# A change to a kernel

A Trainium2 kernel in raw Bass. Each change is traced through the code before it is run; then its result is given, and at the end why.

## The inputs

From the reference program:

~~~python
kernel_name = 'mk_flamingo_gated_d1_seqx_r4_f23f47'
~~~

The reference program's inputs, by name, type and shape:

~~~text
x: float32 [32, 112, 256]
ctx_1024: float32 [32, 375, 256]
g_xattn: float32 [1]
g_ffn: float32 [1]
L0_xattn_Wq: float32 [256, 256]
L0_xattn_bq: float32 [256]
L0_xattn_Wk: float32 [256, 256]
L0_xattn_bk: float32 [256]
L0_xattn_Wv: float32 [256, 256]
L0_xattn_bv: float32 [256]
L0_xattn_Wo: float32 [256, 256]
L0_xattn_bo: float32 [256]
L0_ffn_r1_w: float32 [128, 262]
L0_ffn_r1_b: float32 [128]
L0_ffn_r2_w: float32 [32, 128]
L0_ffn_w_up: float32 [32, 1024, 256]
L0_ffn_w_down: float32 [32, 256, 512]
L0_ffn_a_up: float32 [16, 256, 256]
L0_ffn_a_down: float32 [16, 256, 128]
~~~

## The kernel

This version passes the check below. Parts that the changes do not touch are left out, as marked.

~~~python
from contextlib import ExitStack
import numpy as np
import concourse.bass as bass
from concourse import mybir
F32 = mybir.dt.float32
BF16 = mybir.dt.bfloat16
I32 = mybir.dt.int32
ALU = mybir.AluOpType
ACT = mybir.ActivationFunctionType
X = mybir.AxisListType.X
NB, T, C = 32, 112, 256
NH, DH = 16, 16
WINDOW = 128
assert T <= WINDOW
GB = 4
NG = NB // GB
NT = GB * T
HU = 4
NU = NH // HU
GU = GB * NU
VE = DH + 1
NE, NGRP, INTER, AINTER = 32, 16, 512, 128
HID = 128
NST = 6
TOKENS = NB * T
CAP = int(1.25 * TOKENS / NE)
HC = CAP // 2
ROW = C + NE + 1
BIG = float(1 << 20)
NCH, CHB = 4, NB // 4
DIGITS, DBITS, ROUNDS, CANDS = 3, 10, 5, 3
ABOVE = float(2 << DBITS)
KE = INTER // 128
KD = KE + 1
WE_COLS = 2 * 2 * INTER + KE * C
WA_COLS = 2 * 2 * AINTER + C
SCALE = 0.05
TAB = {}
_at = 0
for _name, _n in (("ident", 128), ("cos", T), ("sin", T), ("causal", T), ("lower", T), ("rev", NE),
                  ("slot0", NE), ("parity", 2), ("chunk", 128)):
    TAB[_name] = slice(_at, _at + _n)
    _at += _n
TAB_COLS = _at
def table():
    t = np.zeros((128, TAB_COLS), np.float32)
    t[:, TAB["ident"]] = np.eye(128)
    half = DH // 2
    freq = (1.0 / 10000.0 ** (np.arange(half, dtype=np.float32) / half)).astype(np.float32)
    ang = np.arange(T, dtype=np.float32)[None, :] * freq[:, None]
    row = np.arange(128)
    t[:, TAB["cos"]] = np.cos(ang)[row % half]
    t[:, TAB["sin"]] = np.sin(ang)[row % half] * np.where(row % DH < half, -1.0, 1.0)[:, None]
    q = np.arange(T)
    t[:T, TAB["causal"]] = np.where(q[None, :] > q[:, None], -1e30, 0.0)
    t[:T, TAB["lower"]] = q[:, None] < q[None, :]
    t[:, TAB["rev"]] = NE - np.arange(NE)
    t[:, TAB["slot0"]] = CAP * np.arange(NE) + BIG
    t[:, TAB["parity"]] = (row[:, None] // DH) % 2 == np.arange(2)[None, :]
    t[:, TAB["chunk"]] = (row[:, None] % NE) == (row[None, :] % NE)
    return t
def search_table():
    cols = 1 + CANDS
    sign = np.array([1, 1, 1, -1], np.float32)
    steps = [4 ** (ROUNDS - 1 - r) for r in range(ROUNDS)] + [0]
    above = [sign * np.array([0] + [j * s - 0.5 for j in range(1, cols)]) for s in steps]
    t = np.zeros((128, (2 * ROUNDS + 3) * cols), np.float32)
    for r in range(ROUNDS):
        t[:, r * 2 * cols:(r * 2 + 1) * cols] = sign * steps[r]
        t[:, (r * 2 + 1) * cols:(r * 2 + 2) * cols] = above[r + 1]
    t[:, -3 * cols:-2 * cols] = sign + above[0]
# ... lines 72 to 74 left out
def wait(eng, sem, value):
    if not (isinstance(value, int) and value <= 0):
        eng.wait_ge(sem, value)
class Plain:
    def __init__(self, sem):
        self.sem = sem
    def __call__(self, eng):
        eng.sem_inc(self.sem, 1)
class Chain:
    def __init__(self, eng, sem):
        self.eng, self.sem, self.base, self.n = eng, sem, 0, 0
    def __call__(self, ins, then=None):
        self.n += 1
        ins.then_inc(self.sem, 1)
        self.eng.wait_ge(self.sem, self.base + self.n)
        if then:
            then(self.eng)
    def enter(self, trip, per_trip):
        self.outer = self.base + self.n
        self.base, self.n, self.per_trip = self.outer + trip * per_trip, 0, per_trip
    def leave(self, trips):
        assert self.n == self.per_trip, (self.sem, self.n, self.per_trip)
        self.base, self.n = self.outer + trips * self.per_trip, 0
FRONT = [(0, "K", 0), (2, "K", 1), (3, "V", 0), (5, "X", 0), (6, "X", 1), (7, "Q", 0), (8, "Q", 1), (13, "V", 1)]
OUT = sorted([(NU * b + 8, "A", b) for b in range(GB)] + [(NU * b + 9, "O", b) for b in range(GB)])
ROUTE = [(GU + 10, "T", 0), (GU + 11, "T", 1), (GU + 14, "S", 0), (GU + 15, "H", 0)]
KINDS = (FRONT, OUT, ROUTE)
FIRST = (0, 0, 1)
STEPS = GU
TURN, WEIGH, ATT = 2, 3, 3
ROTATE = (1, 5, 8, 10)
LN1_STATS, LN1_APPLY = 0, 3
GELU, GELU_TAIL, SHIFTED = 0, 5, (5, 7)
LOGITS = {2: (0,), 3: (1,), 4: (2, 3), 6: (4, 5)}
CHOOSE = {9: (0, 1), 10: (2,), 11: (3,), 12: (4, 5), 13: (6,), 14: (7,), 15: (8, 9)}
LN2_APPLY, XF_STATS = 7, {9: ("mean",), 11: ("zeros0",), 12: ("zeros1",), 13: ("min", "max")}
def at_step(s, lag, front, own, prev):
    found = []
    for kind, items in enumerate(KINDS):
        for n, (when, what, j) in enumerate(items):
            when += lag
            if kind == 0:
                assert when < STEPS
                hit, back = front and when == s, -1
            else:
                hit, back = (own and when == s, 0) if when < STEPS else (prev and when - STEPS == s, 1)
            if hit:
                found.append((kind, back, what, j, n))
    return found
def unit_at(s, lag, own, prev):
    u = s - lag
    return [(0, u)] if u >= 0 and own and u < GU else [(1, u + GU)] if u < 0 and prev else []
BS, BT, BO, BM = (0, 1), (2, 3), 4, (5, 6, 7)
POOL_LINKS, DVE_LINKS = 22, 38
def signal(eng, ins, sem, value):
    ins.then_inc(sem, 1)
    eng.wait_ge(sem, value)
def build(nc, d):
    ctx = ExitStack()
    with ctx:
        program(nc, d, ctx)
def program(nc, d, ctx):
    def sb(name, shape, dt=F32):
        return ctx.enter_context(nc.sbuf_tensor(name, shape, dt))
    def sem(name):
        return ctx.enter_context(nc.semaphore(name))
    tab = sb("tab", [128, TAB_COLS])
    ident = tab[:, TAB["ident"]]
    xf_all = sb("xf_all", [T, NB, ROW])
    hpre = sb("hpre", [HID, TOKENS])
    we = [[sb(f"we{s}{j}", [128, WE_COLS]) for j in range(2)] for s in range(2)]
# ... lines 146 to 148 left out
    banks = [ctx.enter_context(nc.psum_tensor(f"bank{i}", [128, 512], F32)) for i in range(8)]
    ARENA = 25440
    arena = sb("arena", [128, ARENA])
    used = [0]
    def take(parts, shape, dt=F32):
        n = int(np.prod(shape))
        words = n if dt in (F32, I32) else (n + 1) // 2
        a = arena[:, used[0]:used[0] + words]
        used[0] += words
        assert used[0] <= ARENA, used[0]
        a = a if dt == F32 else a.bitcast(dt)
        names = "abcd"[:len(shape)]
        if len(shape) > 1:
            a = a.rearrange(f"p ({' '.join(names)}) -> p {' '.join(names)}", **dict(zip(names, shape)))
        return a[0:parts]
    wq, wk, wv = (take(128, [2, C]) for _ in range(3))
    ctxt = [take(128, [2, NT]) for _ in range(2)]
    xin = take(T, [GB, C])
    xn = take(T, [GB, C])
    xnt = take(128, [2, NT])
    proj = [take(128, [NT]) for _ in range(2)]
    prot = [take(128, [NT]) for _ in range(2)]
    assert NG % 2 == 0
    qt = [take(128, [2, NT])]
    kt = [take(128, [2, NT])]
    free_early = used[0]
    qt.append(take(128, [2, NT]))
    kt.append(take(128, [2, NT]))
    wo = take(128, [2, C])
    bqk = take(128, [4])
# ... lines 179 to 186 left out
    kz = [take(128, [2, 8, T]) for _ in range(2)]
    vx = [take(T, [GB, NH, VE]) for _ in range(2)]
    nmx = [take(T, [HU]) for _ in range(2)]
    pr = [take(T, [HU, T]) for _ in range(2)]
# ... lines 191 to 196 left out
    st = take(T, [GB, NST])
    xft = we[1][0][:, 0:2 * NT].rearrange("p (c t) -> p c t", c=2)
    stt = we[1][0][0:NST, 2 * NT:3 * NT]
    pcos = [we[1][1][:, i * NT:(i + 1) * NT] for i in range(2)]
    spj = [we[1][0][0:T, 3 * NT + i * C:3 * NT + (i + 1) * C] for i in range(2)]
    used[0] = 0
    prb, w0, w1, h1, h2 = (take(T, [NB, NE]) for _ in range(5))
    sc = take(T, [CHB, NCH, NE])
    sc_flat = sc.rearrange("p j c e -> p (j c e)")
    col = [take(T, [NB]) for _ in range(8)]
    assert used[0] <= free_early
    w2 = take(T, [NB, NE])
    se = take(128, [CHB * T])
    F16 = mybir.dt.float16
# ... lines 211 to 221 left out
    thd, thr, cgt = take(NE, [NE]), take(T, [NE]), take(T, [NE])
    ge = take(T, [2, NE, NB], BF16)
    inc = take(T, [2, NE, NB], BF16)
    fresh = take(T, [2, NE, NB], BF16)
    lowb, onesb = take(T, [T], BF16), take(T, [T], BF16)
    ones = take(128, [T])
    dest = take(T, [2, NB], I32)
    used[0] = 0
    xr = [take(HC, [2, ROW]) for _ in range(4)]
# ... lines 231 to 240 left out
    s_fo = sem("filling_out")
    s_setup, s_gate = sem("vector_setup"), sem("gates_ready")
    s_xin = sem("x_in")
    s_ctx = [sem("ctx_in0"), sem("ctx_in1")]
# ... lines 245 to 249 left out
    s_s, s_mx, s_exp, s_ptr = sem("scores_ready"), sem("max_ready"), sem("exp_ready"), sem("probs_turned")
    s_pte = [sem("prt_even"), sem("prt_odd")]
    s_pv, s_att, s_attt, s_x1 = (sem(n) for n in ("pv_done", "att_ready", "attt_ready", "x1_ready"))
    s_ln2, s_rs2, s_mv3, s_st, s_xout, s_xfc = (sem(n) for n in (
        "ln2_stats", "rstd2", "xf_stats", "stats_ready", "x1_stored", "xf_kept"))
    s_mean = sem("xf_mean")
    s_xft, s_ln2a = sem("xft_ready"), sem("xf_ready")
    s_zeros = sem("zeros_ready")
    s_dve, s_act, s_pool = sem("vector_chain"), sem("scalar_chain"), sem("pool_chain")
    x_rows = d["x"].rearrange("(n p) c -> p n c", p=T)
    o_rows = d["out"][0:TOKENS, :].rearrange("(n p) c -> p n c", p=T)
    block = ctx.enter_context(nc.Block())
    plain = Plain(sem("waits_carried"))
    GV = {}
    for s, per in ((s_mv1, 1), (s_rs1, 1), (s_xn, 1), (s_xb, 1), (s_xnt, 2), (s_proj, 4), (s_rot, 4),
                   (s_rope, 4), (s_kz, 4 * GB), (s_v, 2), (s_s, GU), (s_mx, GU), (s_exp, GU), (s_ptr, GU),
                   (s_pte[0], GU // 2), (s_pte[1], GU // 2), (s_pv, GU), (s_att, GB),
                   (s_attt, GB), (s_x1, GB), (s_ln2, 1), (s_ln2a, 1), (s_mean, 1), (s_rs2, 1), (s_mv3, 1), (s_st, 1),
                   (s_xft, 3), (s_xout, 16), (s_xfc, 16)):
        GV[s] = per * NG
    GV[s_xfc] += 1
    for kind in range(3):
        GV[s_m[kind]] = NG * len(KINDS[kind])
        GV[s_mf[kind]] = FIRST[kind] + NG * len(KINDS[kind])
    def attention_done(eng):
        for s, v in GV.items():
            eng.wait_ge(s, v)
    def groups(eng_fori, body, chain=None, per_trip=0):
        body(-1, 1, True, False, False)
        body(0, 0, True, True, False)
        with eng_fori(0, (NG - 2) // 2) as i:
            if chain:
                chain.enter(i, per_trip)
            body(2 * i + 1, 1, True, True, True, i + 2)
            body(2 * i + 2, 0, True, True, True, i + 2)
            if chain:
                chain.leave((NG - 2) // 2)
        body(NG - 1, 1, False, True, True)
        body(NG, 0, False, False, True)
    w_sem = [sem("experts_in0"), sem("experts_in1")]
    s_pair = sem("pair_done")
    s_xs, s_xr = sem("rows_dispatched"), [sem(f"xr_in{i}") for i in range(4)]
    s_added = sem("rows_added")
    def load_pair(p, slot):
        for j in range(2):
            nc.sync.dma_start(we[slot][j][:], d["w_experts"][2 * p + j]).then_inc(w_sem[slot], 16)
        nc.sync.dma_start(wa[slot][:], d["w_adapters"][p]).then_inc(w_sem[slot], 16)
    s_h, s_lg, s_sub, s_e = sem("gelu_ready"), sem("logits_ready"), sem("logits_shifted"), sem("exp_of_logits")
    s_dig, s_ones, s_scr, s_set = sem("digits_in"), sem("ones_ready"), sem("scores_by_token"), sem("scores_turned")
    s_cnt, s_tot, s_thd, s_thr = sem("chunk_counts"), sem("totals"), sem("thresholds"), sem("thresholds_spread")
    s_ge, s_inc, s_slot, s_dest = sem("compared"), sem("prefix_ready"), sem("slots_counted"), sem("destinations")
    s_cand, s_cmp = sem("candidates"), sem("scores_to_compare")
    EARLY = (NG - 2) * GB
    LATE = slice(EARLY, NB)
    def gelu(g):
        h = hpre[:, g * NT:(g + 1) * NT]
        nc.scalar.activation(h, h, ACT.Gelu).then_inc(s_h, 1)
    def routing_scalar(act):
        def shifted_exp(rows, count):
            act.wait_ge(s_sub, count)
            nc.scalar.activation(w0[:, rows, :], w0[:, rows, :], ACT.Exp).then_inc(s_e, 1)
        attention_done(act)
        gelu(NG - 1)
        shifted_exp(LATE, 3)
        act.wait_ge(s_set, 1)
        nc.scalar.copy(se[:, 0:GB * T], banks[2][:, 0:GB * T])
        nc.scalar.copy(se[:, GB * T:], banks[3][:, 0:GB * T]).then_inc(s_set, 1)
        for k in range(DIGITS):
            with nc.scalar.Fori(0, ROUNDS) as r:
                act.wait_ge(s_cand, (ROUNDS + 1) * k + r + 1)
                nc.scalar.activation(junk[2], live[k], ACT.Sign, bias=cand[:, 3:4],
                                     accum_out=cnt[:, 2:3]).then_inc(s_cnt, 1)
    def logits(pe, rows, bank, start=0):
        for b in range(rows.start, rows.stop):
            pe.wait_ge(s_h, b // GB + 1)
            at = start + (b - rows.start) * NE
            last = nc.tensor.matmul(banks[bank][0:T, at:at + NE], hpre[:, b * T:(b + 1) * T], r2t[:],
                                    start=True, stop=True)
        last.then_inc(s_lg, 1)
    def routing_tensor(pe):
        attention_done(pe)
        logits(pe, LATE, BS[0])
        pe.wait_ge(s_scr, 1)
        for j in range(CHB):
            last = nc.tensor.transpose(banks[2 + j // GB][:, (j % GB) * T:(j % GB + 1) * T],
                                       sc_flat[:, j * 128:(j + 1) * 128], ident[0:T, 0:T])
        last.then_inc(s_set, 1)
        with nc.tensor.Fori(0, DIGITS * ROUNDS) as r:
            pe.wait_ge(s_cnt, 2 * r + 2)
            nc.tensor.matmul(banks[4][:, 0:CANDS], tab[:, TAB["chunk"]], cnt, start=True, stop=True).then_inc(s_tot, 1)
        pe.wait_ge(s_thd, 1)
        nc.tensor.matmul(banks[5][0:T, 0:NE], ones[0:NE], thd, start=True, stop=True).then_inc(s_thr, 1)
        part_of = lambda a, w, q: a[:, w, :, q * 16:(q + 1) * 16].rearrange("p e b -> p b e")
        pe.wait_ge(s_ge, 1)
        pe.wait_ge(s_inc, 1)
        for w in range(2):
            for q in range(2):
                out = banks[2 * w + q][0:T, :]
                nc.tensor.matmul(out, lowb, part_of(ge, w, q), start=True, stop=False)
                nc.tensor.matmul(out, onesb, part_of(inc, w, q), start=False, stop=True)
        nc.tensor.matmul(banks[6][0:T, 0:NE], onesb, inc[:, 0, :, NB - 1], start=True, stop=True).then_inc(s_slot, 1)
    over_b = lambda a, n: a.unsqueeze(1).to_broadcast([T, n, NE])
    over_e = lambda a: a.unsqueeze(2).to_broadcast([T, a.shape[1], NE])
    def shift_logits(dve, link, rows, bank, count):
        n = rows.stop - rows.start
        dve.wait_ge(s_lg, count)
        lg = banks[bank][0:T, 0:n * NE].rearrange("p (b e) -> p b e", e=NE)
        link(nc.vector.tensor_reduce(col[0][:, rows], lg, X, ALU.max))
        link(nc.vector.tensor_tensor(w0[:, rows, :], lg, over_e(col[0][:, rows]), ALU.subtract))
        dve.sem_inc(s_sub, 1)
    def choose(dve, link, rows, part, count):
        n = rows.stop - rows.start
        c = [a[:, rows] for a in col]
        p, u, v = (a[:, rows, :] for a in (prb, w0, w1))
        rev = over_b(tab[0:T, TAB["rev"]], n)
        values, top, hit = (p, c[4], h1[:, rows, :]) if part < 5 else (u, c[5], h2[:, rows, :])
        if part == 0:
# ... lines 367 to 387 left out
    def weights(link):
        c, u, v = col, w0, w1
        link(nc.vector.tensor_tensor(c[6], c[4], c[5], ALU.add))
        link(nc.vector.reciprocal(c[7], c[6]))
        link(nc.vector.tensor_scalar(c[7], c[7], gates[0:T, 2:3], None, ALU.mult))
        nc.vector.tensor_tensor(c[4], c[4], c[7], ALU.mult)
        link(nc.vector.tensor_tensor(c[5], c[5], c[7], ALU.mult))
        nc.vector.tensor_tensor(u, h1, over_e(c[4]), ALU.mult)
        link(nc.vector.tensor_tensor(v, h2, over_e(c[5]), ALU.mult))
        link(nc.vector.tensor_tensor(xf_all[:, :, C:C + NE], u, v, ALU.add))
    def routing_vector(dve, link):
        attention_done(dve)
        nc.vector.memset(ones, 1.0).then_inc(s_ones, 1)
        nc.vector.memset(onesb, 1.0).then_inc(s_ones, 1)
        nc.vector.tensor_scalar(lowb, tab[0:T, TAB["lower"]], -1.0, None, ALU.add).then_inc(s_ones, 1)
        link(nc.vector.memset(fresh, 1.0))
        link(nc.vector.memset(fresh[:, :, :, 0], 0.0))
        shift_logits(dve, link, LATE, BS[0], EARLY // GB + 1)
        for part in range(10):
            choose(dve, link, LATE, part, 2)
# ... lines 408 to 498 left out
    LAST = NE - 4
    def experts_sync(sp):
        def load_rows(e, slot):
            nc.sync.dma_start(xr[slot], d["slots"][e]).then_inc(s_xr[slot], 16)
        sp.wait_ge(s_xs, 16 * 2 * NB)
        for e in range(4):
            load_rows(e, e)
# ... lines 506 to 512 left out
    def experts_pool(pool, link):
# ... lines 514 to 523 left out
        for b in range(NB):
            if b % CHB == 0:
                pool.wait_ge(s_dest, b // CHB + 1)
            for k in range(2):
                nc.gpsimd.indirect_dma_start(slots, bass.IndirectOffsetOnAxis(ap=dest[:, k, b:b + 1], axis=0),
                                             xf_all[:, b, :], None, bounds_check=NE * CAP - 1,
                                             oob_is_err=False).then_inc(s_xs, 16)
        def expert(e, j):
            pool.wait_ge(s_yr, e + 1)
            wait(pool, s_added, 32 * e)
            plain(pool)
            for h in range(2):
                nc.gpsimd.indirect_dma_start(d["out"], bass.IndirectOffsetOnAxis(
                    ap=xr[j][:, h, ROW - 1:ROW].bitcast(I32), axis=0), yr[j % 2][:, h, :], None,
                    compute_op=ALU.add).then_inc(s_added, 16)
# ... lines 539 to 544 left out
    def experts_scalar(act):
        def rows_turned(e, j):
            act.wait_ge(s_xrt, e + 1)
            nc.scalar.copy(xet[j % 2].rearrange("p c t -> p (c t)"), banks[4][:, 0:2 * CAP]).then_inc(s_xet, 1)
        def expert(e, j, last):
            for k in range(KD):
                n, m = KD * e + k, KD * j + k
                act.wait_ge(s_up, n + 1)
                wait(act, s_gs, n - 1)
                nc.scalar.activation(th[m % 2], banks[m % 4][:, 0:CAP], ACT.Tanh, scale=0.5).then_inc(s_th, 1)
            if not last:
                rows_turned(e + 1, (j + 1) % 4)
            act.wait_ge(s_yt, e + 1)
            wait(act, s_yw, e - 1)
            nc.scalar.copy(yt[j % 2][:, 0, :], banks[5][:, 0:CAP])
            nc.scalar.copy(yt[j % 2][:, 1, :], banks[6][:, 0:CAP]).then_inc(s_yts, 1)
# ... lines 561 to 568 left out
    def experts_vector(dve, link):
        def turned(e, j):
            dve.wait_ge(s_yw, e + 1)
            wait(dve, s_added, 32 * (e - 1))
            for h in range(2):
                last = nc.vector.tensor_scalar(yr[j % 2][:, h, :], banks[7][0:HC, h * C:(h + 1) * C],
                                               xr[j][:, h, bass.ds(C + e, 1)], None, ALU.mult)
            last.then_inc(s_yr, 1)
        def expert(e, j, first):
            for k in range(KD):
                if k == 1 and not first:
                    turned(e - 1, (j - 1) % 4)
                n, m = KD * e + k, KD * j + k
# ... lines 582 to 599 left out
    def experts_tensor(pe):
        def turn_rows(e, j, loads):
            pe.wait_ge(s_xr[j], 16 * loads)
            wait(pe, s_xet, e)
            for c in range(2):
                for h in range(2):
                    last = nc.tensor.transpose(banks[4][:, c * CAP + h * HC:c * CAP + (h + 1) * HC],
                                               xr[j][:, h, c * 128:(c + 1) * 128], ident[0:HC, 0:HC])
            last.then_inc(s_xrt, 1)
        def up(e, j, k):
            n, m = KD * e + k, KD * j + k
            wait(pe, s_hh, n - 3)
            w, width, at = (we[j // 2][j % 2], INTER, k * 128) if k < KE else (wa[j // 2], AINTER, 0)
            for part in range(2):
                for c in range(2):
                    col0 = c * 2 * width + part * width + at
                    last = nc.tensor.matmul(banks[m % 4][:, part * CAP:(part + 1) * CAP], w[:, col0:col0 + 128],
                                            xet[j % 2][:, c, :], start=(c == 0), stop=(c == 1))
            last.then_inc(s_up, 1)
        def down(e, j, k):
            pe.wait_ge(s_hh, KD * e + k + 1)
            if k == 0:
                wait(pe, s_yts, e)
            w, col0 = (we[j // 2][j % 2], 4 * INTER + k * C) if k < KE else (wa[j // 2], 4 * AINTER)
            for o in range(2):
                last = nc.tensor.matmul(banks[5 + o][:, 0:CAP], w[:, col0 + o * 128:col0 + (o + 1) * 128],
                                        hh[j % 2][:, k, :], start=(k == 0), stop=(k == KD - 1))
            if k == KD - 1:
                last.then_inc(s_yt, 1)
        def turn_back(e, j):
            pe.wait_ge(s_yts, e + 1)
            wait(pe, s_yr, e)
            for h in range(2):
                for o in range(2):
                    last = nc.tensor.transpose(banks[7][0:HC, h * C + o * 128:h * C + (o + 1) * 128],
                                               yt[j % 2][:, o, h * HC:(h + 1) * HC], ident)
            last.then_inc(s_yw, 1)
        def four(i, loads, first, last_four):
            for j in range(4):
                e = 4 * i + j
                if j % 2 == 0:
                    pe.wait_ge(w_sem[j // 2], 48 * loads)
                pe.wait_ge(s_xet, e + 1)
                for k in range(KD):
                    up(e, j, k)
                    if k == 0 and not (first and j == 0):
                        turn_back(e - 1, (j - 1) % 4)
                    if k >= 2:
                        down(e, j, k - 2)
                if j < 3:
                    turn_rows(e + 1, j + 1, loads)
                elif not last_four:
                    turn_rows(e + 1, 0, loads + 1)
                down(e, j, KD - 2)
                down(e, j, KD - 1)
                if j % 2 == 1:
                    pe.wait_ge(s_yt, e + 1)
                    pe.sem_inc(s_pair, 1)
        turn_rows(0, 0, 1)
        four(0, 1, True, False)
        with nc.tensor.Fori(1, NE // 4 - 1) as i:
            four(i, i + 1, False, False)
        four(NE // 4 - 1, NE // 4, False, True)
        turn_back(NE - 1, 3)
    @block.sync
    def _(sp):
        nc.sync.dma_start(ctxt[0], d["ctx"][0]).then_inc(s_ctx[0], 16)
        nc.sync.dma_start(wk, d["wk"]).then_inc(s_first, 16)
        nc.sync.dma_start(gates[:, 0:2], d["gates"].partition_broadcast(128)).then_inc(s_gl, 16)
        nc.sync.dma_start(bqk, d["bqk"]).then_inc(s_first, 16)
        nc.sync.dma_start(xin, x_rows[:, 0:GB, :]).then_inc(s_xin, 16)
        nc.sync.dma_start(tab[:], d["table"]).then_inc(s_tab, 16)
        nc.sync.dma_start(gbo, d["bo"].partition_broadcast(T)).then_inc(s_first, 16)
        nc.sync.dma_start(bvb, d["bv"].partition_broadcast(T)).then_inc(s_const, 16)
        for dst, name in ((wv, "wv"), (wq, "wq"), (wo, "wo"), (r1t, "r1t"), (r1s, "r1s"), (r1b, "r1b"),
                          (r2t[:], "r2t")):
            nc.sync.dma_start(dst, d[name]).then_inc(s_const, 16)
        def fill_slots():
            sp.wait_ge(s_filled, 2)
            with nc.sync.Fori(0, NE) as e:
                nc.sync.dma_start(d["slots"][e], fill).then_inc(s_fo, 16)
            nc.sync.dma_start(d["out"][TOKENS:TOKENS + CAP, :].rearrange("(s p) c -> p s c", p=HC),
                              zero).then_inc(s_fo, 16)
        def group(g, par, front, own, prev, _=1):
            if front and own:
                wait(sp, s_v, 2 * g)
                plain(sp)
                wait(sp, s_proj, 4 * g)
                plain(sp)
                nc.sync.dma_start(ctxt[1 - par], d["ctx"][g + 1]).then_inc(s_ctx[1 - par], 16)
                wait(sp, s_xn, g + 1)
                plain(sp)
                wait(sp, s_xb, g + 1)
                plain(sp)
                nc.sync.dma_start(xin, x_rows[:, bass.ds(GB * (g + 1), GB), :]).then_inc(s_xin, 16)
                if not prev:
                    fill_slots()
                    load_pair(0, 0)
            if prev:
                wait(sp, s_x1, GB * g)
                plain(sp)
                nc.sync.dma_start(o_rows[:, bass.ds(GB * (g - 1), GB), :], x1[1 - par]).then_inc(s_xout, 16)
            if prev:
                wait(sp, s_ln2a, g)
                plain(sp)
# ... lines 705 to 712 left out
    def _(pool):
        link = Chain(pool, s_pool)
        link(nc.gpsimd.memset(hpre[0:HC, 0:2 * ROW + 2 * C], 0.0))
        nc.gpsimd.iota(fill[:, :, ROW - 1].bitcast(I32), pattern=[[HC, 2]], base=TOKENS,
                       channel_multiplier=1).then_inc(s_filled, 1)
        nc.gpsimd.iota(xf_all[:, :, ROW - 1].bitcast(I32), pattern=[[T, NB]], base=0,
                       channel_multiplier=1).then_inc(s_filled, 1)
        nc.gpsimd.memset(half_pow[:, 0:4], -0.5)
        link(nc.gpsimd.memset(half_pow[:, 4:8], 0.5))
        def ln1_rstd(n):
            wait(pool, s_mv1, n + 1)
            plain(pool)
            link(nc.gpsimd.tensor_scalar(tmp4, mv1[:, :, 1], 1e-5, None, ALU.add))
            signal(pool, nc.gpsimd.tensor_tensor(rs1, tmp4, half_pow[:, 0:4], ALU.pow), s_rs1, n + 1)
        def add_bias(n, par):
            wait(pool, s_xin, 16 * (n + 1))
            pool.wait_ge(s_gate, 2)
            wait(pool, s_ln2a, n - 1)
            wait(pool, s_xout, 16 * (n - 1))
            signal(pool, nc.gpsimd.tensor_tensor(x1[par], xin, gbo.unsqueeze(1).to_broadcast([T, GB, C]),
                                                 ALU.add), s_xb, n + 1)
        def rope(n, par, z):
            wait(pool, s_rot, 4 * n + z + 1)
            link(nc.gpsimd.tensor_tensor(prot[z % 2].rearrange("p (b t) -> p b t", b=GB),
                                         prot[z % 2].rearrange("p (b t) -> p b t", b=GB),
                                         tab[:, TAB["sin"]].unsqueeze(1).to_broadcast([128, GB, T]), ALU.mult))
            if z < 2:
                wait(pool, s_kz, 4 * GB * (n - 1))
                dst = kt[par][:, z, :]
            else:
                wait(pool, s_s, GU * (n - 1))
                dst = qt[par][:, z - 2, :]
            signal(pool, nc.gpsimd.tensor_tensor(dst, pcos[z % 2], prot[z % 2], ALU.add), s_rope, 4 * n + z + 1)
        def spread(n, par, b):
            if b == 0:
                wait(pool, s_rope, 4 * n + 2)
            wait(pool, s_s, GU * n + NU * (b - 1))
            for r in range(4):
                rows = slice(32 * r, 32 * r + 32)
                signal(pool, nc.gpsimd.tensor_tensor(
                    kz[b % 2][rows, :, 2 * r:2 * r + 2, :],
                    kt[par][rows, :, b * T:(b + 1) * T].unsqueeze(2).to_broadcast([32, 2, 2, T]),
                    tab[rows, TAB["parity"]].unsqueeze(1).unsqueeze(3).to_broadcast([32, 2, 2, T]),
                    ALU.mult), s_kz, 4 * (GB * n + b) + r + 1)
        def ln2_rstd(r):
            wait(pool, s_ln2, r + 1)
            plain(pool)
            link(nc.gpsimd.tensor_scalar(tmp4, mv2[:, :, 1], 1e-5, None, ALU.add))
            signal(pool, nc.gpsimd.tensor_tensor(rs2, tmp4, half_pow[:, 0:4], ALU.pow), s_rs2, r + 1)
        def router_stats(r):
            wait(pool, s_mean, r + 1)
            plain(pool)
            link(nc.gpsimd.tensor_scalar(tmp4, mv3[:, :, 1], float(C) / (C - 1), None, ALU.mult))
            link(nc.gpsimd.tensor_tensor(st[:, :, 1], tmp4, half_pow[:, 4:8], ALU.pow))
            link(nc.gpsimd.tensor_tensor(tmp4, mv3[:, :, 0], mv3[:, :, 0], ALU.mult))
            link(nc.gpsimd.tensor_tensor(tmp4, tmp4, mv3[:, :, 1], ALU.add), plain)
            link(nc.gpsimd.tensor_scalar(tmp4, tmp4, float(C), None, ALU.mult))
            signal(pool, nc.gpsimd.tensor_tensor(st[:, :, 4], tmp4, half_pow[:, 4:8], ALU.pow), s_st, r + 1)
        def group(g, par, front, own, prev, _=1):
            if own:
                spread(g, par, 1)
            if front:
                ln1_rstd(g + 1)
                rope(g + 1, 1 - par, 0)
            if own:
                spread(g, par, 2)
            if front:
                rope(g + 1, 1 - par, 1)
            if prev:
                ln2_rstd(g - 1)
            if front:
                rope(g + 1, 1 - par, 2)
            if own:
                spread(g, par, 3)
            if prev:
                router_stats(g - 1)
            if front:
                rope(g + 1, 1 - par, 3)
                if not own:
                    spread(g + 1, 1 - par, 0)
                add_bias(g + 1, 1 - par)
                if own:
                    spread(g + 1, 1 - par, 0)
        for i in range(2):
            nc.gpsimd.memset(kz[i], 0.0).then_inc(s_zeros, 1)
        pool.wait_ge(s_zeros, 2)
        pool.wait_ge(s_tab, 16)
        groups(nc.gpsimd.Fori, group, link, POOL_LINKS)
        experts_pool(pool, link)
    @block.scalar
    def _(act):
        act.wait_ge(s_gl, 16)
        nc.scalar.activation(gates[:, 0:2], gates[:, 0:2], ACT.Tanh).then_inc(s_gate, 1)
        act.wait_ge(s_gate, 3)
        def item(q, par, kind, what, j, n):
            src = banks[BM[kind]]
            wait(act, s_m[kind], len(KINDS[kind]) * q + n + 1)
            if what == "X":
                if j == 0:
                    wait(act, s_proj, 4 * q)
                nc.scalar.copy(xnt[:, :, 2 * j * T:2 * (j + 1) * T],
                               src[:, 0:4 * T].rearrange("p (c t) -> p c t", c=2)).then_inc(s_xnt, 1)
                act.wait_ge(s_xnt, 2 * q + j + 1)
                act.sem_inc(s_mf[kind], 1)
            elif what in "KQ":
                z = j + (2 if what == "Q" else 0)
                wait(act, s_rot, 4 * q + z - 1)
                nc.scalar.activation(proj[z % 2], src[:, 0:NT], ACT.Identity, bias=bqk[:, z:z + 1],
                                     scale=1.0 if z < 2 else DH ** -0.5).then_inc(s_proj, 1)
                act.wait_ge(s_proj, 4 * q + z + 1)
                act.sem_inc(s_mf[kind], 1)
            elif what == "T":
                nc.scalar.copy(xft[:, :, 2 * j * T:2 * (j + 1) * T],
                               src[:, 0:4 * T].rearrange("p (c t) -> p c t", c=2)).then_inc(s_xft, 1)
                act.wait_ge(s_xft, 3 * q + j + 1)
                act.sem_inc(s_mf[kind], 1)
            elif what == "S":
                nc.scalar.copy(stt, src[0:NST, 0:NT]).then_inc(s_xft, 1)
                act.wait_ge(s_xft, 3 * q + 3)
                act.sem_inc(s_mf[kind], 1)
            elif what == "A":
                wait(act, s_x1, GB * q + j)
                nc.scalar.copy(attt, src[:, 0:2 * T].rearrange("p (c t) -> p c t", c=2)).then_inc(s_attt, 1)
                act.wait_ge(s_attt, GB * q + j + 1)
                act.sem_inc(s_mf[kind], 1)
            elif what == "H":
                act.wait_ge(s_fo, 16 * (NE + 1))
                nc.scalar.activation(hpre[:, bass.ds(q * NT, NT)], src[:, 0:NT], ACT.Identity,
                                     bias=r1b[:, 0:1]).then_inc(s_mf[kind], 1)
        def group(g, par, front, own, prev, _=1):
            for s in range(STEPS):
                for back, u in unit_at(s, TURN, own, prev):
                    if u % 2 == 1:
                        wait(act, s_ptr, GU * (g - back) + u + 1)
# ... lines 847 to 849 left out
                if own:
                    wait(act, s_mx, GU * g + s + 1)
                    wait(act, s_ptr, GU * g + s - 1)
                    for j in range(HU):
                        last = nc.scalar.activation(pr[s % 2][:, j, :], banks[BS[s % 2]][0:T, j * T:(j + 1) * T],
                                                    ACT.Exp, bias=nmx[s % 2][:, j:j + 1])
                    last.then_inc(s_exp, 1)
                for kind, back, what, j, n in at_step(s, 0, front, own, prev):
                    if what not in "VO":
                        item(g - back, (par + back) % 2, kind, what, j, n)
                if own and not front and s == GELU:
                    act.wait_ge(s_mf[2], FIRST[2] + len(ROUTE) * EARLY // GB)
                    for early in range(EARLY // GB):
                        gelu(early)
                if own and not front and s == SHIFTED[-1] + 1:
                    act.wait_ge(s_sub, 2)
                    nc.scalar.activation(w0[:, 0:EARLY, :], w0[:, 0:EARLY, :], ACT.Exp).then_inc(s_e, 1)
                if not own and not front and s == GELU_TAIL:
                    act.wait_ge(s_mf[2], FIRST[2] + len(ROUTE) * (NG - 1))
                    gelu(NG - 2)
# ... lines 870 to 873 left out
    def _(dve):
        link = Chain(dve, s_dve)
        for par in range(2):
            nc.vector.memset(vx[par], 1.0).then_inc(s_setup, 1)
        dve.wait_ge(s_tab, 16)
        nc.vector.tensor_copy(identb, tab[0:T, TAB["ident"]][:, 0:T]).then_inc(s_setup, 1)
        nc.vector.tensor_copy(causalb, tab[0:T, TAB["causal"]]).then_inc(s_setup, 1)
        dve.wait_ge(s_setup, 4)
        dve.wait_ge(s_gate, 1)
        dve.wait_ge(s_first, 16 * 3)
        nc.vector.tensor_scalar(gates[:, 2:3], gates[:, 1:2], 0.5, None, ALU.mult).then_inc(s_setup, 1)
        nc.vector.tensor_scalar(gbo, gbo, gates[0:T, 0:1], None, ALU.mult).then_inc(s_gate, 1)
        nc.vector.tensor_scalar(bqk[:, 2:4], bqk[:, 2:4], DH ** -0.5, None, ALU.mult).then_inc(s_gate, 1)
        def ln1_stats(n):
            wait(dve, s_xin, 16 * (n + 1))
            wait(dve, s_xn, n)
            for b in range(GB):
                last = nc.vector.bn_stats(bns[:, b, :], xin[:, b, :])
            link(last, plain)
            for b in range(GB):
                last = nc.vector.bn_aggr(mv1[:, b, :], bns[:, b, :])
            link(last)
            dve.sem_inc(s_mv1, 1)
        def ln1_apply(n):
            wait(dve, s_rs1, n + 1)
            wait(dve, s_xnt, 2 * n)
            for b in range(GB):
                last = nc.vector.tensor_scalar(xn[:, b, :], xin[:, b, :], mv1[:, b, 0:1], rs1[:, b:b + 1],
                                               ALU.subtract, ALU.mult)
            signal(dve, last, s_xn, n + 1)
        def rotate(n, z):
            wait(dve, s_proj, 4 * n + z + 1)
            wait(dve, s_rope, 4 * n + z - 1)
            plain(dve)
            nc.vector.stream_shuffle(prot[z % 2], proj[z % 2],
                                     mask=[i + DH // 2 if i % DH < DH // 2 else i - DH // 2 for i in range(32)])
            nc.vector.tensor_tensor(pcos[z % 2].rearrange("p (b t) -> p b t", b=GB),
                                    proj[z % 2].rearrange("p (b t) -> p b t", b=GB),
                                    tab[:, TAB["cos"]].unsqueeze(1).to_broadcast([128, GB, T]),
                                    ALU.mult).then_inc(s_rot, 1)
        def values(q, par, j, kind, n):
            wait(dve, s_m[kind], len(KINDS[kind]) * q + n + 1)
            wait(dve, s_pv, GU * (q - 1))
            nc.vector.tensor_tensor(
                vx[par][:, 2 * j:2 * j + 2, :, 0:DH],
                banks[BM[kind]][0:T, 0:2 * C].rearrange("p (b h d) -> p b h d", b=2, h=NH),
                bvb.rearrange("p (h d) -> p h d", h=NH).unsqueeze(1).to_broadcast([T, 2, NH, DH]),
                ALU.add).then_inc(s_v, 1)
            dve.wait_ge(s_v, 2 * q + j + 1)
            dve.sem_inc(s_mf[kind], 1)
# ... lines 924 to 941 left out
        def ln2_apply(r, par):
            wait(dve, s_rs2, r + 1)
            wait(dve, s_xfc, 1 + 16 * r)
            for b in range(GB):
                last = nc.vector.tensor_scalar(xf[:, b, :], x1[par][:, b, :], mv2[:, b, 0:1], rs2[:, b:b + 1],
                                               ALU.subtract, ALU.mult)
            signal(dve, last, s_ln2a, r + 1)
        def xf_stats(r, part):
# ... lines 950 to 963 left out
            else:
# ... lines 965 to 972 left out
                if part == "zeros1":
                    link(nc.vector.tensor_scalar(st[:, :, 5], st[:, :, 5], 1.0 / C, None, ALU.mult))
        def group(g, par, front, own, prev, _=1):
            for s in range(STEPS):
                for back, u in unit_at(s, WEIGH + ATT + 1, own, prev):
# ... lines 978 to 984 left out
                if own:
                    wait(dve, s_s, GU * g + s + 1)
                    nc.vector.tensor_reduce(nmx[s % 2], banks[BS[s % 2]][0:T, 0:HU * T].rearrange(
                        "p (h k) -> p h k", h=HU), X, ALU.max, negate=True).then_inc(s_mx, 1)
                for back, u in unit_at(s, TURN, own, prev):
                    if u % 2 == 0:
                        wait(dve, s_ptr, GU * (g - back) + u + 1)
                        wait(dve, s_pv, GU * (g - back) + u - 1)
                        nc.vector.tensor_copy(prt[0].rearrange("p a b -> p (a b)"),
                                              banks[BT[0]][0:T, 0:HU * T]).then_inc(s_pte[0], 1)
                for kind, back, what, j, n in at_step(s, 1, front, own, prev):
                    if what == "V":
                        values(g - back, (par + back) % 2, j, kind, n)
                    elif what == "O":
                        residual(g - back, (par + back) % 2, j, kind, n)
                if front and s == LN1_STATS:
                    ln1_stats(g + 1)
                if prev and s == LN2_APPLY:
                    ln2_apply(g - 1, 1 - par)
                if front and s == LN1_APPLY:
                    ln1_apply(g + 1)
                for part in XF_STATS.get(s, ()) if prev else ():
                    xf_stats(g - 1, part)
                if front and s in ROTATE:
                    rotate(g + 1, ROTATE.index(s))
                if own and not front:
                    if s == SHIFTED[0]:
                        for done, value in ((s_v, 2 * NG), (s_proj, 4 * NG), (s_rope, 4 * NG), (s_xb, NG),
# ... lines 1013 to 1021 left out
        experts_vector(dve, link)
    @block.tensor
    def _(pe):
        def item(q, par, loads, kind, what, j, n):
            out = banks[BM[kind]]
            wait(pe, s_mf[kind], FIRST[kind] + len(KINDS[kind]) * q + n)
            if what in "XT":
                rows = xn if what == "X" else xf
                if what == "X":
                    wait(pe, s_xn, q + 1)
                else:
                    wait(pe, s_ln2a, q + 1)
                for c in range(2):
                    for h in range(2):
                        last = nc.tensor.transpose(out[:, (2 * c + h) * T:(2 * c + h + 1) * T],
                                                   rows[:, 2 * j + h, c * 128:(c + 1) * 128], ident[0:T, 0:T])
            elif what in "KQ":
                if what == "K":
                    pe.wait_ge(s_ctx[par], 16 * loads)
                else:
                    wait(pe, s_xnt, 2 * (q + 1))
                w, src = (wk, ctxt[par]) if what == "K" else (wq, xnt)
                for c in range(2):
                    last = nc.tensor.matmul(out[:, 0:NT], w[:, c, j * 128:(j + 1) * 128], src[:, c, :],
                                            start=(c == 0), stop=(c == 1))
            elif what == "A":
                wait(pe, s_att, GB * q + j + 1)
                for c in range(2):
                    last = nc.tensor.transpose(out[:, c * T:(c + 1) * T], att[:, c * 128:(c + 1) * 128],
                                               ident[0:T, 0:T])
            elif what == "O":
                wait(pe, s_attt, GB * q + j + 1)
                for c in range(2):
                    last = nc.tensor.matmul(out[0:T, 0:C], attt[:, c, :], wo[:, c, :],
                                            start=(c == 0), stop=(c == 1))
            elif what == "V":
                pe.wait_ge(s_ctx[par], 16 * loads)
                for h in range(2):
                    for c in range(2):
                        last = nc.tensor.matmul(out[0:T, h * C:(h + 1) * C],
                                                ctxt[par][:, c, (2 * j + h) * T:(2 * j + h + 1) * T], wv[:, c, :],
                                                start=(c == 0), stop=(c == 1))
            elif what == "S":
                wait(pe, s_st, q + 1)
                wait(pe, s_mv3, q + 1)
                for b in range(GB):
                    last = nc.tensor.transpose(out[0:NST, b * T:(b + 1) * T], st[:, b, :], ident[0:T, 0:T])
            elif what == "H":
                wait(pe, s_xft, 3 * (q + 1))
                for c in range(2):
                    nc.tensor.matmul(out[:, 0:NT], r1t[:, c, :], xft[:, c, :], start=(c == 0), stop=False)
                last = nc.tensor.matmul(out[:, 0:NT], r1s, stt, start=False, stop=True)
            last.then_inc(s_m[kind], 1)
        def scores(g, par, s):
            b, k = s // NU, s % NU
            out = banks[BS[s % 2]][0:T, 0:HU * T]
            if s == 0:
                wait(pe, s_rope, 4 * (g + 1))
            if k == 0:
                wait(pe, s_kz, 4 * (GB * g + b + 1))
            nc.tensor.matmul(out, identb, causalb.unsqueeze(1).to_broadcast([T, HU, T]), start=True, stop=False)
            t, h = divmod(HU * k, 8)
            nc.tensor.matmul(out, qt[par][:, t, b * T:(b + 1) * T], kz[b % 2][:, t, h:h + HU, :],
                             start=False, stop=True).then_inc(s_s, 1)
        def turn(q, u):
            wait(pe, s_exp, GU * q + u + 1)
            wait(pe, s_pte[u % 2], GU // 2 * q + u // 2)
            for j in range(HU):
                last = nc.tensor.transpose(banks[BT[u % 2]][0:T, j * T:(j + 1) * T], pr[u % 2][:, j, :],
                                           ident[0:T, 0:T])
            last.then_inc(s_ptr, 1)
        def weigh(q, par, u):
            b, k = u // NU, u % NU
            if u == 0:
                wait(pe, s_v, 2 * (q + 1))
            if k == 0:
                wait(pe, s_att, GB * q + b)
            wait(pe, s_pte[u % 2], GU // 2 * q + u // 2 + 1)
            for j in range(HU):
                h = HU * k + j
                last = nc.tensor.matmul(banks[BO][0:T, h * VE:(h + 1) * VE], prt[u % 2][:, j, :],
                                        vx[par][:, b, h, :], start=True, stop=True)
            last.then_inc(s_pv, 1)
        def group(g, par, front, own, prev, loads=1):
            for s in range(STEPS):
                for back, u in unit_at(s, TURN, own, prev):
                    turn(g - back, u)
                if own:
                    scores(g, par, s)
                for kind, back, what, j, n in at_step(s, 0, front, own, prev):
                    if what == "V" and j == 0 and not own:
                        pe.wait_ge(s_const, 16 * 8)
                        pe.wait_ge(s_tab, 16)
                        pe.wait_ge(s_setup, 4)
                    item(g - back, (par + back) % 2, loads, kind, what, j, n)
                for back, u in unit_at(s, WEIGH, own, prev):
                    weigh(g - back, (par + back) % 2, u)
                for early in LOGITS.get(s, ()) if own and not front else ():
                    if early == 0:
                        pe.wait_ge(s_mf[0], len(FRONT) * NG)
                    if early == GB:
                        pe.wait_ge(s_sub, 1)
                    logits(pe, slice(early * GB, (early + 1) * GB), BM[0], early % GB * GB * NE)
        pe.wait_ge(s_first, 16 * 3)
        pe.sem_inc(s_mf[2], FIRST[2])
        groups(nc.tensor.Fori, group)
        routing_tensor(pe)
        experts_tensor(pe)
def kernel(**inputs):
    import concourse.bacc as bacc
    from concourse.bass_utils import run_bass_kernel_spmd
    a = {n: np.asarray(v) for n, v in inputs.items()}
    halves = lambda w: np.ascontiguousarray(w.T.reshape(2, 128, -1).transpose(1, 0, 2))
    up = a["L0_ffn_w_up"].transpose(0, 2, 1).reshape(NE, 2, 128, 2 * INTER).transpose(0, 2, 1, 3).reshape(NE, 128, -1)
    down = a["L0_ffn_w_down"].transpose(0, 2, 1).reshape(NE, KE, 128, C).transpose(0, 2, 1, 3).reshape(NE, 128, -1)
    aup = a["L0_ffn_a_up"].transpose(0, 2, 1).reshape(NGRP, 2, 128, 2 * AINTER).transpose(0, 2, 1, 3)
    adown = a["L0_ffn_a_down"].transpose(0, 2, 1)
    r1 = a["L0_ffn_r1_w"]
    ctx_t = a["ctx_1024"][:, :T].transpose(2, 0, 1).reshape(2, 128, NG, NT).transpose(2, 1, 0, 3)
    arrays = {
        "x": a["x"].reshape(TOKENS, C),
        "ctx": ctx_t,
        "table": table(),
        "search": search_table(),
        "wq": halves(a["L0_xattn_Wq"]), "wk": halves(a["L0_xattn_Wk"]),
        "wv": halves(a["L0_xattn_Wv"]), "wo": halves(a["L0_xattn_Wo"]),
        "bqk": np.concatenate([a["L0_xattn_bk"].reshape(2, 128), a["L0_xattn_bq"].reshape(2, 128)]).T,
        "bv": a["L0_xattn_bv"], "bo": a["L0_xattn_bo"],
        "gates": np.concatenate([a["g_xattn"], a["g_ffn"]]),
        "r1t": halves(r1[:, :C]), "r1s": r1[:, C:].T, "r1b": a["L0_ffn_r1_b"].reshape(HID, 1),
        "r2t": a["L0_ffn_r2_w"].T,
        "w_experts": np.concatenate([up, down], axis=2),
        "w_adapters": np.concatenate([aup.reshape(NGRP, 128, -1), adown], axis=2),
    }
    arrays = {f"{n}_in": np.ascontiguousarray(v) for n, v in arrays.items()}
    nc = bacc.Bacc("TRN2", target_bir_lowering=False, num_devices=1)
    d = {n[:-3]: nc.dram_tensor(n, v.shape, mybir.dt.from_np(v.dtype), kind="ExternalInput").ap()
         for n, v in arrays.items()}
    d["out"] = nc.dram_tensor("rows_out", (TOKENS + CAP, C), F32, kind="ExternalOutput").ap()
    slots = nc.dram_tensor("slots", (NE * CAP, ROW), F32).ap()
    d["slots_flat"] = slots
    d["slots"] = slots.rearrange("(e s p) c -> e p s c", e=NE, s=2)
    build(nc, d)
    r = run_bass_kernel_spmd(nc, [arrays], core_ids=[0])
    return r.results[0]["rows_out"][:TOKENS].reshape(NB, T, C)
~~~

## The check

Each version is built for the chip and then run in the instruction-level simulator with its race detector on. The run must end, and the outputs must be finite and agree with the reference within bounds. A version can fail by a data race, a semaphore race, a deadlock, NaN or inf, wrong values, a read of memory that it has not written, or a refusal by the build. The simulator fills memory that was never written with NaN and refuses most reads of bytes that still belong to an earlier tile.

## Change 1, to the kernel above

~~~diff
--- before.py
+++ after.py
@@ -29,6 +29,7 @@
 BIG = float(1 << 20)
 NCH, CHB = 4, NB // 4
 DIGITS, DBITS, ROUNDS, CANDS = 3, 10, 5, 3
+WARM = 12
 ABOVE = float(2 << DBITS)
 KE = INTER // 128
 KD = KE + 1
@@ -286,6 +287,10 @@
                 chain.leave((NG - 2) // 2)
         body(NG - 1, 1, False, True, True)
         body(NG, 0, False, False, True)
+    def keep_warm(times, data):
+        data = data[0:T, 0:NT].bitcast(BF16)
+        for _ in range(times):
+            nc.tensor.matmul(banks[BS[0]][0:T, 0:NT], data[:, 0:T], data[:, 0:NT], start=True, stop=True)
     w_sem = [sem("experts_in0"), sem("experts_in1")]
     s_pair = sem("pair_done")
     s_xs, s_xr = sem("rows_dispatched"), [sem(f"xr_in{i}") for i in range(4)]
@@ -655,6 +660,8 @@
                 if j % 2 == 1:
                     pe.wait_ge(s_yt, e + 1)
                     pe.sem_inc(s_pair, 1)
+        pe.wait_ge(s_xs, 16 * 2 * NB)
+        keep_warm(WARM, tab)
         turn_rows(0, 0, 1)
         four(0, 1, True, False)
         with nc.tensor.Fori(1, NE // 4 - 1) as i:
@@ -778,6 +785,8 @@
                 spread(g, par, 2)
             if front:
                 rope(g + 1, 1 - par, 1)
+                if not own:
+                    spread(g + 1, 1 - par, 0)
             if prev:
                 ln2_rstd(g - 1)
             if front:
@@ -788,8 +797,6 @@
                 router_stats(g - 1)
             if front:
                 rope(g + 1, 1 - par, 3)
-                if not own:
-                    spread(g + 1, 1 - par, 0)
                 add_bias(g + 1, 1 - par)
                 if own:
                     spread(g + 1, 1 - par, 0)
@@ -1114,6 +1121,8 @@
                         pe.wait_ge(s_tab, 16)
                         pe.wait_ge(s_setup, 4)
                     item(g - back, (par + back) % 2, loads, kind, what, j, n)
+                    if not own and not prev:
+                        keep_warm(3, vx[1].rearrange("p b h e -> p (b h e)"))
                 for back, u in unit_at(s, WEIGH, own, prev):
                     weigh(g - back, (par + back) % 2, u)
                 for early in LOGITS.get(s, ()) if own and not front else ():
@@ -1122,6 +1131,8 @@
                     if early == GB:
                         pe.wait_ge(s_sub, 1)
                     logits(pe, slice(early * GB, (early + 1) * GB), BM[0], early % GB * GB * NE)
+        pe.wait_ge(s_setup, 2)
+        keep_warm(WARM, vx[1].rearrange("p b h e -> p (b h e)"))
         pe.wait_ge(s_first, 16 * 3)
         pe.sem_inc(s_mf[2], FIRST[2])
         groups(nc.tensor.Fori, group)
~~~

### Trace

1. Hunks in order.
- `WARM = 12` is new.
- `keep_warm` views 448 fp32 columns of 112 partitions as BF16 and multiplies into `banks[0][0:T, 0:448]`.
- `experts_tensor` gains a wait on `s_xs` for 1024 and `keep_warm(12, tab)`.
- The Pool `group` moves `spread(g + 1, 1 - par, 0)` for `not own` from after rope 3 to after rope 1, before `add_bias`.
- The PE `group`, only when `not own and not prev`, adds three matmuls on `vx[1]` after each item.
- The PE prologue adds a wait `s_setup >= 2` and 12 matmuls on `vx[1]`.

2. Operand legality. `vx[1]` flattens to 4·16·17 = 1088 fp32 columns and `tab` has 770, so 448 fits both. The view has 896 BF16 columns. Stationary is [112,112], moving [112,448], output 448 fp32 = 1792 bytes, inside one 2 KiB bank. Both operands are BF16 from SBUF, with output to PSUM; this is legal.

3. Prologue: is `vx[1]` written before the read? The DVE issues `nc.vector.memset(vx[par], 1.0).then_inc(s_setup, 1)` twice, before the two copies that follow `s_tab`. All these increments come from the DVE; the Trainium skill calls its queue strict FIFO, so the second is the `vx[1]` memset. 1.0 splits into BF16 0x0000 and 0x3f80, both finite. The memsets need nothing from PE, so the new wait ends.

4. Does the later `values` overwrite `vx[1]` under a warm read? In body(-1), q = 0 and par = (1-1)%2 = 0, so `vx[0]` is written. `vx[1]` is first written for q = 1, in body(0), after `s_m[0]` from a PE matmul issued behind every warm one. The Trainium skill says MATMULs start and complete in program order, which orders the write.

5. Bank 0 at the front. Body(-1) has only FRONT items, into bank 5; no score uses bank 0. At body(0), `scores` opens bank 0 with `start=True` on the same engine, and the DVE reads after `s_s`. The 8 items give 24 warm matmuls, with no reader between.

6. Moved spread, body(-1): n = 0, par = 0, b = 0. `wait(pool, s_rope, 4 * n + 2)` needs 2, and rope 1 has just signalled exactly 2. The `s_s` wait is -4 and is skipped. `kz[0]` was zeroed under `s_zeros >= 2`; the signals run 1 to 4. PE still takes `s_rope >= 4` and `s_kz >= 4` before the first score. Spread reads `kt[0]`, while ropes 2 and 3 write `qt[0]`. No `link` is added, and body(-1) is outside the loop that asserts 22. That move closes.

7. Second warm: does bank 0 still have a DVE reader? Slot counts occupy banks 0 to 3 until the DVE forms `dest`; those lines of routing_vector are left out. Pool dispatch waits for `s_dest` up to 4, and 64 DMAs bring `s_xs` to 64·16 = 1024, the value `sp` also awaits. Dispatch therefore follows the destinations. No printed dispatch step needs PE after `s_slot`, so no cycle appears.

8. Are the bytes of `tab` sound as BF16? The stationary takes BF16 0..111, which is fp32 columns 0..55 of `ident`: 0 or 1.0, finite halves. The moving takes BF16 0..447, fp32 columns 0..223: all 128 of `ident` and `cos` for t = 0..95. Each cosine's low 16 mantissa bits become a BF16 number of their own.

9. Run the row with row%8 = 7. Its frequency is 10000^(-7/8) ≈ 3.16e-4. At t = 2 the angle is 6.32e-4 and cos ≈ 1 - 2.0e-7. Spacing below 1.0 is 5.96e-8, so the value is about three steps under 1.0: 0x3f7ffffd. Its low half, 0xfffd, has exponent all ones and a nonzero mantissa: a BF16 NaN. A rounding error of one step leaves another NaN. Its position is 2·(128+2) = 260, inside the 448. For t up to about 12 the low halves also lie in 0xff80..0xffff.

10. Effect: output column 260 sums products over 112 partitions, including NaN at rows 7, 15 and so on. A zero weight times NaN is NaN, so every output partition of that column in bank 0 is NaN, in every one of the 12 matmuls.

11. Does it reach the output? `up(0, 0, 0)` writes bank 0 columns 0..279 (CAP = 140) with `start=(c == 0)`, which overwrites. The printed Tanh reads columns 0..139 after `s_up`. The vector side of `expert` is left out. No printed path carries the NaN into `out`.

12. Weighing: order, slots and waits close. What remains is certain on every schedule: matmuls that read and produce NaN on the way, although the bank is overwritten afterwards. The forecast is a failure by a non-finite value at the second warm-up; the doubt is whether a discarded NaN in PSUM is refused.

Verdict before the run: it produces NaN or inf (chance of passing: 30 in 100).

### Result

The version produced NaN or inf.

~~~text
NonfiniteError: tab has 280 nan elements, 0.5580357142857143%
~~~

## Trying a fix

Steps 8 and 9 found this fault: `keep_warm(WARM, tab)` reads low halves of `cos` as BF16. The message's 280 elements at 0.558% imply 50176, exactly the moving operand's 112 by 448. The refusal is of the operand read, not of the output considered in step 10.

~~~diff
--- before.py
+++ after.py
@@ -289,7 +289,8 @@
         body(NG, 0, False, False, True)
     def keep_warm(times, data):
-        data = data[0:T, 0:NT].bitcast(BF16)
+        data = data[0:T, 0:T // 2].bitcast(BF16)
         for _ in range(times):
-            nc.tensor.matmul(banks[BS[0]][0:T, 0:NT], data[:, 0:T], data[:, 0:NT], start=True, stop=True)
+            nc.tensor.matmul(banks[BS[0]][0:T, 0:NT], data, data.unsqueeze(1).to_broadcast([T, HU, T]),
+                             start=True, stop=True)
     w_sem = [sem("experts_in0"), sem("experts_in1")]
     s_pair = sem("pair_done")
~~~

Both operands now use 56 fp32 columns as 112 BF16 columns, so `tab` supplies only `ident`, with halves 0 or 1.0, and `vx[1]` still supplies ones and zeros. The broadcast repeats them `HU` times, keeping 448 output columns and every warm-up. The existing causal matmul uses the same moving form and flat output. Sums stay at most 112. Remaining doubt: a race that the early stop hid, at bank 0 or through the new semaphore waits. Chance of passing: 89 in 100.

The patched version passed the check.

The pass confirms that the non-finite operand was the only fault the check reports; it is no run on a chip. The patch cures it by changing what is read, with no order added and all 48 warm matmuls kept at 448 output columns. It gives up distinct moving data: 112 BF16 columns repeat four times, at the `vx[1]` sites too. Both edited lines ran together, so neither is proven alone.

## Why change 1 failed

The rule comes from the message: the simulator objects to a non-finite operand, whatever becomes of the product. A bitcast keeps bits and converts nothing, so each half of an fp32 word has to be finite as BF16 by itself. Before the change the BF16 operands printed for the front, `identb` and `causalb`, were made by `tensor_copy`, which converts the values, and the table's cosines were read as fp32.

On a chip the NaN would reach bank 0 only. `up` starts with `start=(c == 0)`, which by the Trainium skill overwrites, and it covers columns 0 to 279, while the printed Tanh reads 0 to 139. On the printed lines only the checker objects; part of the vector reader is left out, and no chip run is shown.

The trace in hindsight. The forecast of a failure was right. Step 9 decided it and holds on a recount: 10000^(-7/8) is 3.16e-4, and half the square of 6.32e-4 is 2.0e-7, about three spacings of 5.96e-8. The range "t up to about 12" also holds: 0.84·t² stays below 128 through t = 12. Also recounted: 770 table columns, 24 front matmuls, 64·16 = 1024, CAP 140.

The doubt in step 12, whether a discarded NaN in PSUM is refused, is overtaken, since the operand read already fails. Steps 7 and 11 leaned on left-out lines. The failing run did not reach those of step 11; the patched version, which keeps the second warm-up and the moved spread, passed with correct values and no race reported.

To carry over. When a change bitcasts fp32 data to BF16 for matmuls, even ones whose result is thrown away, check the bit patterns of both halves: words of exactly 0 or 1.0 are safe, while cosines 1 to 127 spacings below 1.0 give NaN in the low half, and this simulator rejects them at the operand.
